# A change to a kernel

A Trainium2 kernel in Tile for eight cores. Each change is traced through the code before it is run; then its result is given, and at the end why.

## The inputs

From the reference program:

~~~python
kernel_name = 'mk_xattn_ffn_d1_seqx_r8_068f8f'
~~~

The reference program's inputs, by name, type and shape, before any split over the cores:

~~~text
x: bfloat16 [8, 128, 512]
ctx_4096: bfloat16 [8, 128, 512]
L0_xattn_Wq: bfloat16 [512, 4096]
L0_xattn_Wk: bfloat16 [512, 512]
L0_xattn_Wv: bfloat16 [512, 512]
L0_xattn_Wo: bfloat16 [4096, 512]
L0_ffn_w_gate: bfloat16 [1376, 512]
L0_ffn_w_up: bfloat16 [1376, 512]
L0_ffn_w_down: bfloat16 [512, 1376]
~~~

## The kernel

This version passes the check below. Parts that the changes do not touch are left out, as marked.

~~~python
from concourse import mybir
from concourse.masks import make_identity
F32 = mybir.dt.float32
BF16 = mybir.dt.bfloat16
U16 = mybir.dt.uint16
I16 = mybir.dt.int16
ALU = mybir.AluOpType
ACTF = mybir.ActivationFunctionType
AX = mybir.AxisListType
H = 512
I_ALL = 1376
IS = I_ALL // 8
NCH = 11
WGU = 4 * 2 * IS
WDC = NCH * 64
QMAX = 65535.0
MAGIC = 12582912.0
EPS = 1e-5
ATT_SCALE = 1.0 / (128.0 ** 0.5)
def input_shard_spec():
    ax = ("core_a", "core_b", "hbm")
    return {
        "x": (ax, None, None),
        "ctx_4096": (ax, None, None),
        "L0_ffn_w_gate": (ax, None),
        "L0_ffn_w_up": (ax, None),
        "L0_ffn_w_down": (ax, None),
    }
def kernel(tc, ins, outs):
    nc = tc.nc
    groups = [list(range(8))]
    out = outs[0]
    with (
        tc.sbuf_pool(name="const", bufs=1) as cst,
        tc.sbuf_pool(name="big", bufs=1) as big,
# ... lines 36 to 42 stand in the diff
        ct = big.tile([128, H], BF16, name="ct")
        wk = big.tile([128, 4, 512], BF16, name="wk")
        wv = big.tile([128, 4, 512], BF16, name="wv")
        wq = [big.tile([128, 4, 1024], BF16, name=f"wq{g}") for g in range(4)]
        wo = [big.tile([128, 8, 512], BF16, name=f"wo{g}") for g in range(4)]
        wgu_n = big.tile([128, 3, 512], BF16, name="wgu_n")
        wd_n = big.tile([128, 768], BF16, name="wd_n")
        nc.vector.memset(wgu_n[:, 2, :], 0.0)
        nc.vector.memset(wd_n[64:128, 608:768], 0.0)
        kview = ins["L0_xattn_Wk"][:, :].rearrange("(c p) n -> p c n", p=128)
        vview = ins["L0_xattn_Wv"][:, :].rearrange("(c p) n -> p c n", p=128)
        qview = ins["L0_xattn_Wq"][:, :].rearrange("(c p) n -> p c n", p=128)
        oview = ins["L0_xattn_Wo"][:, :].rearrange("(h p) n -> p h n", p=128)
        wg_d, wu_d, wd_d = ins["L0_ffn_w_gate"], ins["L0_ffn_w_up"], ins["L0_ffn_w_down"]
        nc.sync.dma_start(out=xt[:], in_=ins["x"][0])
        nc.scalar.dma_start(out=ct[:], in_=ins["ctx_4096"][0])
        nc.sync.dma_start(out=wk[:], in_=kview)
        nc.scalar.dma_start(out=wq[0][:, :, 0:512], in_=qview[:, :, 0:512])
        nc.sync.dma_start(out=wv[:], in_=vview)
        nc.scalar.dma_start(out=wq[0][:, :, 512:1024], in_=qview[:, :, 512:1024])
        nc.sync.dma_start(out=wgu_n[:, 0, :], in_=wg_d[0:128, :])
        nc.sync.dma_start(out=wgu_n[:, 1, :], in_=wu_d[0:128, :])
        nc.sync.dma_start(out=wgu_n[0:44, 2, :], in_=wg_d[128:IS, :])
        nc.sync.dma_start(out=wgu_n[64:108, 2, :], in_=wu_d[128:IS, :])
        nc.sync.dma_start(out=wd_n[0:64, :], in_=wd_d[:, 0:768])
        nc.sync.dma_start(out=wd_n[64:128, 0:608], in_=wd_d[:, 768:I_ALL])
        for g in range(3):
            nc.sync.dma_start(out=wq[g + 1][:], in_=qview[:, :, (g + 1) * 1024:(g + 2) * 1024])
            nc.sync.dma_start(out=wo[g][:], in_=oview[:, g * 8:g * 8 + 8, :])
# ... lines 72 to 93 stand in the diff
            rstd = cst.tile([128, 1], F32, name=f"rstd{tag}")
            nc.vector.bn_stats(st6[:], src)
            nc.vector.bn_aggr(mv[:], st6[:])
            ve = cst.tile([128, 1], F32, name=f"ve{tag}")
            nc.vector.tensor_scalar(ve[:], mv[:, 1:2], EPS, None, ALU.add)
            nc.gpsimd.tensor_tensor(rstd[:], ve[:], nhalf[:], ALU.pow)
# ... lines 100 to 110 stand in the diff
                tc.psum_pool(name="ptr", bufs=2) as ptr,
                tc.psum_pool(name="pmm", bufs=2) as pmm,
                tc.psum_pool(name="psc", bufs=3) as psc,
            ):
                hsT = big.tile([128, 4, 256], BF16, name="hsT")
                tps = ptr.tile([128, 8, 128], BF16, name="tps")
                for c in range(4):
                    nc.tensor.transpose(tps[:, c, :], ct[:, c * 128:(c + 1) * 128], identb[:])
                mv, rstd = ln_stats(xt[:], "a")
                nc.vector.tensor_copy(hsT[:, :, 0:128], tps[:, 0:4, :])
                xn = big.tile([128, H], BF16, name="xn")
                nc.vector.tensor_scalar(xn[:], xt[:], mv[:, 0:1], rstd[:], ALU.subtract, ALU.mult)
                tps = ptr.tile([128, 8, 128], BF16, name="tps")
                for c in range(4):
                    nc.tensor.transpose(tps[:, c, :], xn[:, c * 128:(c + 1) * 128], identb[:])
                nc.vector.tensor_copy(hsT[:, :, 128:256], tps[:, 0:4, :])
                kT = big.tile([128, 4, 256], BF16, name="kT")
                vt = big.tile([128, 2, 512], BF16, name="vt")
                for half in range(2):
                    ps = pmm.tile([128, 512], F32, name="mm")
                    for j in range(2):
                        kvh = half * 2 + j
                        for c in range(4):
                            nc.tensor.matmul(
                                ps[:, j * 256:(j + 1) * 256],
                                lhsT=wk[:, c, kvh * 128:(kvh + 1) * 128],
                                rhs=hsT[:, c, :], start=c == 0, stop=c == 3)
                    nc.scalar.copy(kT[:, half * 2:half * 2 + 2, :].rearrange("p a b -> p (a b)"), ps[:])
                def v_proj(t):
                    ps = pmm.tile([128, 512], F32, name="mm")
                    for c in range(4):
                        nc.tensor.matmul(ps[:], lhsT=hsT[:, c, t * 128:(t + 1) * 128],
                                         rhs=wv[:, c, :], start=c == 0, stop=c == 3)
                    nc.scalar.copy(vt[:, t, :], ps[:])
                acc = pacc.tile([128, 512], F32, name="acc")
                nc.tensor.matmul(acc[:], lhsT=identb[:], rhs=xt[:], start=True, stop=False)
                def q_proj(i):
                    qT = att.tile([128, 4, 128], BF16, name="qT", bufs=3)
                    g, b = divmod(i, 2)
                    ps = pmm.tile([128, 512], F32, name="mm")
                    for j in range(4):
                        hh = b * 4 + j
                        for c in range(4):
                            nc.tensor.matmul(
                                ps[:, j * 128:(j + 1) * 128],
                                lhsT=wq[g][:, c, hh * 128:(hh + 1) * 128],
                                rhs=hsT[:, c, 128:256], start=c == 0, stop=c == 3)
                    nc.scalar.activation(qT[:].rearrange("p a b -> p (a b)"), ps[:], ACTF.Copy, scale=ATT_SCALE)
                    return qT
                def scores(i, qT):
                    g = i // 2
                    P = att.tile([128, 4, 256], BF16, name="P", bufs=3)
                    nm = att.tile([128, 4], F32, name="nm", bufs=3)
                    rs = att.tile([128, 4], F32, name="rs", bufs=3)
                    ri = att.tile([128, 4], F32, name="ri", bufs=3)
                    Pn = att.tile([128, 4, 256], BF16, name="Pn", bufs=3)
                    sss = []
                    for b in range(2):
                        ss = psc.tile([128, 2, 256], F32, name="ss")
                        sss.append(ss)
                        for j in range(2):
                            nc.tensor.matmul(ss[:, j, :], lhsT=qT[:, b * 2 + j, :], rhs=kT[:, g, :],
                                             start=True, stop=True)
                        nc.vector.tensor_reduce(nm[:, b * 2:b * 2 + 2], ss[:], AX.X, ALU.max, negate=True)
                    for b in range(2):
                        for j in range(2):
                            h = b * 2 + j
                            nc.scalar.activation(P[:, h, :], sss[b][:, j, :], ACTF.Exp,
                                                 bias=nm[:, h:h + 1], accum_out=rs[:, h:h + 1])
                    def fin():
                        for b in range(2):
                            nc.vector.reciprocal(ri[:, b * 2:b * 2 + 2], rs[:, b * 2:b * 2 + 2])
                            for j in range(2):
                                h = b * 2 + j
                                nc.gpsimd.tensor_scalar(Pn[:, h, :], P[:, h, :], ri[:, h:h + 1], 1.0,
                                                        ALU.mult, ALU.mult)
                        return Pn
                    return fin
                def p_tr(Pn):
                    tps = ptr.tile([128, 8, 128], BF16, name="tps")
# ... lines 191 to 211 left out
                def quant_a(k, lo, w):
# ... lines 213 to 220 left out
                    q3 = qi[:].rearrange("p (n b) -> p n b", b=32)
                    f3 = wf[:].rearrange("p (n b) -> p n b", b=32)
                    nc.vector.tensor_reduce(am[:], s3, AX.X, ALU.max, apply_absolute_value=True)
                    nc.vector.tensor_scalar(sc[:], am[:], 1.0 / 7.0, 1e-12, ALU.mult, ALU.max)
                    nc.vector.reciprocal(iv[:], sc[:])
                    nc.vector.tensor_tensor(q3, s3, iv[:].unsqueeze(2).broadcast_to([128, nb, 32]), ALU.mult)
                    nc.vector.tensor_scalar(qi[:], qi[:], -8.0, 7.0, ALU.max, ALU.min)
                    nc.gpsimd.tensor_tensor(f3, q3, sc[:].unsqueeze(2).broadcast_to([128, nb, 32]), ALU.mult)
                    qw[k] = wf
                d4 = wsend[:, 0:WGU].rearrange("p (c f) -> p c f", c=4)
                d3 = wsend[:, WGU:].rearrange("p (c f) -> p c f", c=NCH)
                def quant_b(k):
                    wf = qw[k]
                    tps = ptr.tile([128, 8, 128], BF16, name="tps")
                    for c in range(4 if k < 3 else 6):
                        nc.tensor.transpose(tps[:, c, :], wf[:, c * 128:(c + 1) * 128], identb[:])
                    if k < 2:
                        nc.vector.tensor_copy(d4[:, :, k * IS:k * IS + 128], tps[:, 0:4, :])
                    elif k == 2:
                        nc.vector.tensor_copy(d4[:, :, 128:IS], tps[:, 0:4, 0:44])
                        nc.vector.tensor_copy(d4[:, :, IS + 128:2 * IS], tps[:, 0:4, 64:108])
                    else:
                        nc.vector.tensor_copy(d3[:, 0:6, :], tps[:, 0:6, 0:64])
                        nc.vector.tensor_copy(d3[:, 6:11, :], tps[:, 0:5, 64:128])
                qTs, fin, Pn, oT = {}, {}, {}, None
                qTs[0] = q_proj(0)
                v_proj(0)
                fin[0] = scores(0, qTs[0])
                v_proj(1)
                qTs[1] = q_proj(1)
                quant_a(0, 0, 512)
                fin[1] = scores(1, qTs[1])
                Pn[0] = fin[0]()
                quant_a(1, 512, 512)
                for i in range(8):
                    if i + 2 < 8:
                        qTs[i + 2] = q_proj(i + 2)
                    pT = p_tr(Pn[i])
                    if i + 1 < 8:
                        Pn[i + 1] = fin[i + 1]()
                    if oT is not None:
                        wo_mm(i - 1, oT)
                    if i + 2 < 8:
                        fin[i + 2] = scores(i + 2, qTs[i + 2])
                    oT = pv(i, pT)
                    if i < 2:
                        quant_a(i + 2, 1024 if i == 0 else 0, 512 if i == 0 else 768)
                    if i < 2:
                        quant_b(i)
                    if i in (2, 3):
                        quant_b(i)
                    if i == 3:
                        inc_g = cc.remote_dma_broadcast_einops(wall[:], wsend[:], remote_sem=sem_w,
                                                               repeat="R p f -> S p R f")
                wo_mm(7, oT)
                cc.wait_inc(sem_w, inc_g, acquire=[wall[:]])
                x1 = big.tile([128, H], F32, name="x1")
                mv, rstd = ln_stats(acc[:], "b")
                rm = cst.tile([128, 2], F32, name="rm")
                nc.vector.tensor_reduce(rm[:, 0:1], acc[:], AX.X, ALU.max)
                nc.vector.tensor_reduce(rm[:, 1:2], acc[:], AX.X, ALU.min, negate=True)
                st0 = cst.tile([128, 2], F32, name="st0")
                nc.vector.tensor_scalar(st0[:, 0:1], rm[:, 0:1], mv[:, 0:1], rstd[:], ALU.subtract, ALU.mult)
                nc.vector.tensor_scalar(st0[:, 1:2], rm[:, 1:2], mv[:, 0:1], rstd[:], ALU.add, ALU.mult)
                hn = big.tile([128, H], F32, name="hn")
                nc.vector.tensor_scalar(hn[:], acc[:], mv[:, 0:1], rstd[:], ALU.subtract, ALU.mult)
                nc.scalar.copy(x1[:], acc[:])
                wm = pmm.tile([128, 512], F32, name="mm")
                for _ in range(9):
                    nc.tensor.matmul(wm[:], lhsT=identb[:], rhs=wv[:, 0, :], start=True, stop=True)
            with (
                tc.sbuf_pool(name="ffn", bufs=1) as ffn,
                tc.psum_pool(name="pgu", bufs=1, reuse_waits="tile") as pgu,
            ):
                ub = [pgu.tile([128, 512], F32, name=f"ub{r}") for r in range(4)]
                gb = [pgu.tile([128, 512], F32, name=f"gb{r}") for r in range(4)]
                wscr = [3]
                def warm(n, w=512):
                    for _ in range(n):
                        nc.tensor.matmul(ub[wscr[0]][:, 0:w], lhsT=identb[:], rhs=wv[:, 0, 0:w], start=True, stop=True)
                CW = 2 * IS
                def small(n, tag):
                    return ffn.tile([128, n], F32, name=tag)
# ... lines 304 to 312 stand in the diff
                        k, n = self.k, self.n
                        loc = ffn.tile([n, 1], F32, name=f"loc{k}")
                        nc.vector.tensor_reduce(loc[:], self.pt, AX.X, ALU.max)
# ... lines 316 to 331 stand in the diff
                        zq = ffn.tile([128, 1], U16, name=f"zq{k}")
                        nc.vector.reciprocal(rec[:], self.pb[:, 0:1])
                        nc.vector.scalar_tensor_tensor(zq[:], rec[:], floor, self.pb[:, 1:2], ALU.min, ALU.mult)
                        if sign is None:
                            nc.vector.tensor_scalar(inv[:], rec[:], floor, None, ALU.min)
                        else:
                            nc.vector.tensor_scalar(inv[:], rec[:], floor, sign, ALU.min, ALU.mult)
                        nc.vector.tensor_copy(zp[:], zq[:])
                        if neg:
                            nzp = small(1, f"nzp{k}")
                            nc.vector.tensor_scalar(nzp[:], zq[:], -1.0, None, ALU.mult)
                            return inv, zp, nzp
                        return inv, zp
                e0 = Exch(0, 2)
                e0.transpose(st0[:])
                e0.send()
                warm(4)
                e0.gather()
                warm(3)
                inv0, zp0 = e0.params(1e12)
                hq = ffn.tile([128, H], U16, name="hq")
                hb = ffn.tile([128, H], BF16, name="hb")
                hT = ffn.tile([128, 4, 128], BF16, name="hT")
                for hf in range(2):
                    sl = slice(hf * 256, hf * 256 + 256)
                    nc.vector.tensor_scalar(hq[:, sl], hn[:, sl], inv0[:], zp0[:], ALU.mult, ALU.add)
                    nc.vector.tensor_scalar(hb[:, sl], hq[:, sl], zp0[:], None, ALU.subtract)
                    tb = ub[hf][:].bitcast(BF16)
                    for c in range(2):
                        nc.tensor.transpose(tb[:, c * 128:(c + 1) * 128],
                                            hb[:, hf * 256 + c * 128:hf * 256 + (c + 1) * 128], identb[:])
                    nc.scalar.copy(hT[:, 2 * hf:2 * hf + 2, :].rearrange("p a b -> p (a b)"), tb[:, 0:256])
                s0, hsh, F1 = small(1, "s0"), small(1, "hsh"), small(1, "F1")
# ... lines 365 to 498 stand in the diff
                nc.vector.memset(ob[:, I_ALL:], 0.0)
                e3.gather()
                warm(3)
                inv3, zp3 = e3.params(F3[:])
                s3 = small(1, "s3")
                oT2 = ffn.tile([128, NCH, 128], BF16, name="oT2")
                dn = [ub[0][:, 0:256], ub[1][:, 0:256]]
                def down(hf, c):
                    nc.tensor.matmul(dn[hf].rearrange("p (a b) -> p a b", a=4), lhsT=oT2[:, c, :],
                                     rhs=wall[:, 4 * hf:4 * hf + 4, WGU + c * 64:WGU + (c + 1) * 64],
                                     start=c == 0, stop=c == NCH - 1)
# ... lines 510 to 520 stand in the diff
                        nc.tensor.transpose(tb[:, (c - lo) * 128:(c - lo + 1) * 128],
                                            ob[:, c * 128:(c + 1) * 128], identb[:])
                    nc.scalar.copy(oT2[:, lo:hi, :].rearrange("p a b -> p (a b)"), tb[:, 0:(hi - lo) * 128])
# ... lines 524 to 532 stand in the diff
                    sl = slice(hf * 256, hf * 256 + 256)
                    nc.vector.scalar_tensor_tensor(osend[hf][:], dn[hf], s3[:], x1[:, sl], ALU.mult, ALU.add)
                    inc = cc.remote_dma_broadcast_einops(oall[hf][:], osend[hf][:], remote_sem=sem_o[hf],
                                                         repeat="R p f -> S p R f")
                    cc.wait_inc(sem_o[hf], inc, acquire=[oall[hf][:]])
        ov = out[:, :, :].rearrange("r p f -> p r f")
        nc.sync.dma_start(out=ov[:, :, 0:256], in_=oall[0][:])
        nc.scalar.dma_start(out=ov[:, :, 256:512], in_=oall[1][:])
~~~

## The check

Each version is built for the chip and then run in the instruction-level simulator with its race detector on. The run must end, and the outputs must be finite and agree with the reference within bounds. A version can fail by a data race, a semaphore race, a deadlock, NaN or inf, wrong values, a read of memory that it has not written, or a refusal by the build. The simulator fills memory that was never written with NaN and refuses most reads of bytes that still belong to an earlier tile. Tile gives a tile its slot at its first write; tiles of one tag take their slots in the order in which the code first writes them, while other ready work may be reordered; a deadlock over slots is found when the kernel is built. The race detector takes semaphore waits and drains, with what follows from them, as order. Queue order serves between TensorE's matmuls and transposes, except in the row-tile case below; on another engine it does not order a compute instruction's write after an earlier compute instruction's read, whatever the distance. It also counts as data races, when nothing orders them, two engines on one PSUM bank and 32-partition quadrant, reads included; two matmuls from different row tiles of one tiling mode into one bank and quadrant; and two Pool instructions in which different Q7 cores both read or both write the same 16 partitions, the cores being counted from each operand's start partition. A wait on an engine's compute instruction covers its earlier compute instructions. Most reads of SBUF or PSUM bytes last written under another tensor's name are refused, padding included.

## Change 1, to the kernel above

~~~diff
--- before.py
+++ after.py
@@ -36,7 +36,7 @@
     ):
         wsend = big.tile([128, WGU + WDC], BF16, name="wsend")
         wall = big.tile([128, 8, WGU + WDC], BF16, name="wall")
-        rx = [big.tile([n, 9, 1], F32, name=f"rx{i}") for i, n in enumerate((2, 2, 2, 1, 2))]
+        rx = [big.tile([n, 9, 1], F32, name=f"rx{i}") for i, n in enumerate((2, 2, 3, 2))]
         osend = [big.tile([128, H // 2], BF16, name=f"osend{i}") for i in range(2)]
         oall = [big.tile([128, 8, H // 2], BF16, name=f"oall{i}") for i in range(2)]
         xt = big.tile([128, H], BF16, name="xt")
@@ -72,22 +72,19 @@
         nc.sync.dma_start(out=wo[3][:], in_=oview[:, 24:32, :])
         identb = cst.tile([128, 128], BF16, name="identb")
         identf = cst.tile([128, 128], F32, name="identf")
-        ones = cst.tile([2, 128], F32, name="ones")
-        mask2 = cst.tile([2, 2], F32, name="mask2")
-        mask1 = cst.tile([1, 2], F32, name="mask1")
-        vec2 = cst.tile([1, 2], F32, name="vec2")
+        mask2 = cst.tile([2, 3], F32, name="mask2")
+        mask3 = cst.tile([3, 3], F32, name="mask3")
         nhalf = cst.tile([128, 1], F32, name="nhalf")
         make_identity(nc, identb[:])
         make_identity(nc, identf[:])
-        nc.vector.memset(ones[:], 1.0)
         nc.vector.memset(nhalf[:], -0.5)
         for r in rx:
             nc.vector.memset(r[:, 8, :], 0.0)
         nc.vector.memset(mask2[:, 0:1], 1.0 / QMAX)
-        nc.vector.memset(mask1[:, 0:1], 1.0 / QMAX)
-        nc.vector.memset(mask1[:, 1:2], 1.0)
-        nc.vector.memset(vec2[:], 0.0)
         nc.vector.tensor_copy(mask2[:, 1:2], identf[0:2, 1:2])
+        nc.vector.tensor_copy(mask2[:, 2:3], identf[0:2, 0:1])
+        nc.vector.tensor_scalar(mask3[:, 0:1], identf[0:3, 2:3], -1.0 / QMAX, 1.0 / QMAX, ALU.mult, ALU.add)
+        nc.vector.tensor_copy(mask3[:, 1:3], identf[0:3, 1:3])
         def ln_stats(src, tag):
             st6 = cst.tile([128, 6], F32, name=f"st6{tag}")
             mv = cst.tile([128, 2], F32, name=f"mv{tag}")
@@ -100,11 +97,11 @@
             return mv, rstd
         with tc.manual_schedule(), tc.collective(
             replica_groups=groups,
-            sems=8,
+            sems=7,
             shared_outs=[wall[:], *(r[:, 0:8, :] for r in rx), *(o[:] for o in oall)],
         ) as cc:
             sem_w, *sem_x = cc.sems
-            sem_o = sem_x[5:7]
+            sem_o = sem_x[4:6]
             with (
                 tc.sbuf_pool(name="att", bufs=2) as att,
                 tc.psum_pool(name="pacc", bufs=1) as pacc,
@@ -304,9 +301,9 @@
                 class Exch:
                     def __init__(self, k, n):
                         self.k, self.n = k, n
-                        i = (2, 0, 2, 0, 2)[k]
+                        i = (2, 0, 2, 0)[k]
                         self.pt = gb[i][0:n, 344:472]
-                        self.pb = gb[i + 1][:, 344 + 2 * k:346 + 2 * k]
+                        self.pb = gb[i + 1][:, 344 + 4 * k:347 + 4 * k]
                     def transpose(self, st):
                         nc.tensor.transpose(self.pt, st, identf[:])
                     def send(self):
@@ -316,16 +313,12 @@
                         inc = cc.remote_dma_broadcast_einops(rx[k][:, 0:8, :], loc[:], remote_sem=sem_x[k],
                                                              repeat="R p f -> S p R f")
                         cc.wait_inc(sem_x[k], inc, acquire=[rx[k][:, 0:8, :]])
-                    def gather(self, vec=None):
+                    def gather(self):
                         k, n = self.k, self.n
-                        self.gm = ffn.tile([n, 1], F32, name=f"gm{k}")
-                        nc.vector.tensor_reduce(self.gm[:], rx[k][:].rearrange("p a b -> p (a b)"), AX.X, ALU.max)
-                        self.dg = ffn.tile([n, 2], F32, name=f"dg{k}")
-                        if vec is None:
-                            nc.vector.tensor_scalar(self.dg[:], mask2[:], self.gm[:], None, ALU.mult)
-                        else:
-                            nc.vector.scalar_tensor_tensor(self.dg[:], mask1[:], self.gm[:], vec, ALU.mult, ALU.add)
-                        nc.tensor.matmul(self.pb, lhsT=ones[0:n, :], rhs=self.dg[:], start=True, stop=True)
+                        gm = ffn.tile([n, 1], F32, name=f"gm{k}")
+                        nc.vector.tensor_reduce(gm[:], rx[k][:].rearrange("p a b -> p (a b)"), AX.X, ALU.max)
+                        nc.tensor.matmul(self.pb, lhsT=gm[:].broadcast_to([n, 128]),
+                                         rhs=mask2[:] if n == 2 else mask3[:], start=True, stop=True)
                     def params(self, floor, sign=None, neg=False):
                         k = self.k
                         rec, inv, zp = small(1, f"rec{k}"), small(1, f"inv{k}"), small(1, f"zp{k}")
@@ -365,134 +358,145 @@
                 nc.vector.tensor_scalar(s0[:], e0.pb[:, 0:1], 1e-12, None, ALU.max)
                 nc.vector.tensor_scalar(hsh[:], s0[:], 0.5, None, ALU.mult)
                 nc.vector.tensor_scalar(F1[:], s0[:], 1e12, None, ALU.mult)
-                rg, ru = small(8, "rg"), small(8, "ru")
-                st1, stu = small(2, "st1"), small(2, "stu")
+                rg = small(8, "rg")
+                st1, stu, pn = small(2, "st1"), small(3, "stu"), small(3, "pn")
                 rgv = rg[:].rearrange("p (a b) -> p a b", a=2)
-                ruv = ru[:].rearrange("p (a b) -> p a b", a=2)
+                tr = ffn.tile([128, I_ALL], F32, name="tr")
+                t1 = ffn.tile([128, I_ALL], F32, name="t1")
+                junk = ffn.tile([128, CW], BF16, name="junk")
+                ue = ffn.tile([128, I_ALL], BF16, name="ue")
+                qg = ffn.tile([128, I_ALL], U16, name="qg")
+                qu = ffn.tile([128, I_ALL], U16, name="qu")
+                th = ffn.tile([128, I_ALL], F32, name="th")
+                sq = ffn.tile([128, I_ALL], U16, name="sq")
+                pp = ffn.tile([128, I_ALL], F32, name="pp")
+                uf = ffn.tile([128, I_ALL], F32, name="uf")
+                cs = [slice(j * CW, (j + 1) * CW) for j in range(4)]
                 def gu_mm(bank, j, up):
                     for c in range(4):
                         off = c * 2 * IS + up * IS
                         nc.tensor.matmul(bank[:, 0:CW].rearrange("p (a b) -> p a b", a=2), lhsT=hT[:, c, :],
                                          rhs=wall[:, 2 * j:2 * j + 2, off:off + IS], start=c == 0, stop=c == 3)
-                def mx(dst, bank, j):
-                    nc.vector.tensor_reduce(dst[:, 0, j:j + 1], bank[:, 0:CW], AX.X, ALU.max)
-                def mn(dst, bank, j):
-                    nc.vector.tensor_reduce(dst[:, 1, j:j + 1], bank[:, 0:CW], AX.X, ALU.min, negate=True)
+                def raw_sig(j):
+                    nc.scalar.activation(tr[:, cs[j]], gb[j][:, 0:CW], ACTF.Tanh, scale=hsh[:])
+                    nc.gpsimd.tensor_scalar(t1[:, cs[j]], tr[:, cs[j]], 1.0, 1.0, ALU.mult, ALU.add)
+                def u_copy(j):
+                    nc.scalar.copy(ue[:, cs[j]], ub[j][:, 0:CW])
+                def raw_min(j):
+                    nc.vector.tensor_tensor_reduce(junk[:], t1[:, cs[j]], gb[j][:, 0:CW], -1.0,
+                                                   0.0 if j == 0 else pn[:, j - 1:j], ALU.mult, ALU.max,
+                                                   pn[:, j:j + 1] if j < 3 else stu[:, 2:3])
+                def q_gate(j):
+                    nc.scalar.activation(qg[:, cs[j]], gb[j][:, 0:CW], ACTF.Identity, bias=zp1[:], scale=inv1[:])
+                def sig(j):
+                    nc.scalar.activation(th[:, cs[j]], qg[:, cs[j]], ACTF.Tanh, bias=hbias[:], scale=hs[:])
+                    nc.gpsimd.tensor_scalar(sq[:, cs[j]], th[:, cs[j]], 32768.0, 32768.0, ALU.mult, ALU.add)
+                def silu(j):
+                    nc.vector.scalar_tensor_tensor(pp[:, cs[j]], qg[:, cs[j]], zp1[:], sq[:, cs[j]],
+                                                   ALU.subtract, ALU.mult)
+                def u_fold():
+                    ops = (ALU.max, ALU.min)
+                    cur = [ue, ue]
+                    for w in (688, 344, 172):
+                        nxt = []
+                        for col, op in enumerate(ops):
+                            f = ffn.tile([128, w], BF16, name=f"f{w}{col}")
+                            nc.vector.tensor_tensor(f[:], cur[col][:, 0:w], cur[col][:, w:2 * w], op)
+                            nxt.append(f)
+                        cur = nxt
+                    for col, op in enumerate(ops):
+                        nc.vector.tensor_reduce(stu[:, col:col + 1], cur[col][:], AX.X, op, negate=col == 1)
                 for j in range(4):
                     gu_mm(gb[j], j, 0)
-                    mx(rgv, gb[j], j)
-                    mn(rgv, gb[j], j)
+                    nc.vector.tensor_reduce(rgv[:, 0, j:j + 1], gb[j][:, 0:CW], AX.X, ALU.max)
+                    nc.vector.tensor_reduce(rgv[:, 1, j:j + 1], gb[j][:, 0:CW], AX.X, ALU.min, negate=True)
+                    if j < 3:
+                        raw_sig(j)
                 nc.vector.tensor_reduce(st1[:], rgv, AX.X, ALU.max)
+                e1 = Exch(1, 2)
                 gu_mm(ub[0], 0, 1)
-                e1 = Exch(1, 2)
                 gu_mm(ub[1], 1, 1)
                 e1.transpose(st1[:])
                 gu_mm(ub[2], 2, 1)
                 gu_mm(ub[3], 3, 1)
+                u_copy(0)
+                u_copy(1)
+                raw_sig(3)
+                u_copy(2)
+                u_copy(3)
                 e1.send()
-                for j in range(2):
-                    mx(ruv, ub[j], j)
-                    mn(ruv, ub[j], j)
+                raw_min(0)
                 e1.gather()
-                mx(ruv, ub[2], 2)
+                raw_min(1)
                 inv1, zp1 = e1.params(F1[:])
-                hs, hbias = small(1, "hs"), small(1, "hbias")
+                hs, hbias, cp = small(1, "hs"), small(1, "hbias"), small(1, "cp")
                 nc.vector.tensor_scalar(hs[:], e1.pb[:, 0:1], hsh[:], 0.5e-12, ALU.mult, ALU.max)
                 nc.vector.tensor_scalar(hbias[:], zp1[:], hs[:], -1.0, ALU.mult, ALU.mult)
-                qg = ffn.tile([128, I_ALL], U16, name="qg")
-                qu = ffn.tile([128, I_ALL], U16, name="qu")
-                th = ffn.tile([128, I_ALL], F32, name="th")
-                sq = ffn.tile([128, I_ALL], U16, name="sq")
-                dd = ffn.tile([128, I_ALL], F32, name="dd")
-                pp = ffn.tile([128, I_ALL], F32, name="pp")
-                uf = ffn.tile([128, I_ALL], F32, name="uf")
-                cs = [slice(j * CW, (j + 1) * CW) for j in range(4)]
-                def q_act(dst, bank, j, inv, zp):
-                    nc.scalar.activation(dst[:, cs[j]], bank[:, 0:CW], ACTF.Identity, bias=zp[:], scale=inv[:])
-                def q_dve(dst, bank, j, inv, zp):
-                    nc.vector.tensor_scalar(dst[:, cs[j]], bank[:, 0:CW], inv[:], zp[:], ALU.mult, ALU.add)
-                q_dve(qg, gb[0], 0, inv1, zp1)
-                nzp1 = small(1, "nzp1")
-                nc.vector.tensor_scalar(nzp1[:], zp1[:], -1.0, None, ALU.mult)
-                q_act(qg, gb[1], 1, inv1, zp1)
-                q_act(qg, gb[2], 2, inv1, zp1)
-                q_dve(qg, gb[3], 3, inv1, zp1)
-                r2 = small(4, "r2")
-                st2 = small(1, "st2")
-                for j in (1, 0):
-                    nc.gpsimd.tensor_scalar(dd[:, cs[j]], qg[:, cs[j]], nzp1[:], 1.0, ALU.add, ALU.mult)
-                for j in range(4):
-                    nc.scalar.activation(th[:, cs[j]], qg[:, cs[j]], ACTF.Tanh, bias=hbias[:], scale=hs[:])
-                    nc.gpsimd.tensor_scalar(sq[:, cs[j]], th[:, cs[j]], 32768.0, 32768.0, ALU.mult, ALU.add)
-                def dd_dve(j):
-                    nc.vector.tensor_scalar(dd[:, cs[j]], qg[:, cs[j]], zp1[:], None, ALU.subtract)
-                def pp_dve(j, init, dst):
-                    nc.vector.tensor_tensor_reduce(pp[:, cs[j]], dd[:, cs[j]], sq[:, cs[j]], -1.0, init,
-                                                   ALU.mult, ALU.max, dst)
-                mn(ruv, ub[2], 2)
-                mx(ruv, ub[3], 3)
-                dd_dve(2)
-                pp_dve(0, 0.0, r2[:, 0:1])
-                mn(ruv, ub[3], 3)
-                nc.vector.tensor_reduce(stu[:], ruv, AX.X, ALU.max)
-                eu = Exch(2, 2)
+                qm = ffn.tile([128, 1], U16, name="qm")
+                tm = small(1, "tm")
+                sm = ffn.tile([128, 1], U16, name="sm")
+                pm, mxr = small(1, "pm"), small(1, "mxr")
+                nc.vector.tensor_scalar(qm[:], e1.pb[:, 2:3], inv1[:], zp1[:], ALU.mult, ALU.add)
+                raw_min(2)
+                raw_min(3)
+                q_gate(0)
+                q_gate(1)
+                sig(0)
+                sig(1)
+                q_gate(2)
+                sig(2)
+                q_gate(3)
+                sig(3)
+                nc.scalar.activation(tm[:], qm[:], ACTF.Tanh, bias=hbias[:], scale=hs[:])
+                u_fold()
+                eu = Exch(2, 3)
                 eu.transpose(stu[:])
-                pp_dve(1, 0.0, r2[:, 1:2])
-                dd_dve(3)
+                silu(0)
                 eu.send()
-                pp_dve(2, 0.0, r2[:, 2:3])
-                nc.vector.tensor_reduce(r2[:, 3:4], r2[:, 0:3], AX.X, ALU.max)
-                pp_dve(3, r2[:, 3:4], st2[:])
-                e2 = Exch(3, 1)
-                e2.transpose(st2[:])
-                e2.send()
-                qm = ffn.tile([1, 1], U16, name="qm")
-                tm = ffn.tile([1, 1], F32, name="tm")
-                sm = ffn.tile([1, 1], U16, name="sm")
-                pm = ffn.tile([1, 1], F32, name="pm")
-                nc.vector.tensor_scalar(qm[:], e1.gm[0:1, :], inv1[0:1, :], zp1[0:1, :], ALU.mult, ALU.add)
-                nc.scalar.activation(tm[:], qm[:], ACTF.Tanh, bias=hbias[0:1, :], scale=hs[0:1, :])
+                silu(1)
+                nc.vector.tensor_scalar(cp[:], hs[:], 2.0 / 65536.0, None, ALU.mult)
+                silu(2)
                 nc.vector.tensor_scalar(sm[:], tm[:], 32768.0, 32768.0, ALU.mult, ALU.add)
-                nc.vector.scalar_tensor_tensor(pm[:], qm[:], zp1[0:1, :], sm[:], ALU.subtract, ALU.mult)
-                nc.vector.tensor_scalar(vec2[:, 0:1], pm[:], 0.0, 1.0 / QMAX, ALU.max, ALU.mult)
-                cp, F2 = small(1, "cp"), small(1, "F2")
-                nc.vector.tensor_scalar(cp[:], hs[:], 2.0 / 65536.0, None, ALU.mult)
-                nc.vector.tensor_scalar(F2[:], cp[:], 1e12, None, ALU.mult)
                 eu.gather()
+                silu(3)
+                nc.vector.scalar_tensor_tensor(pm[:], qm[:], zp1[:], sm[:], ALU.subtract, ALU.mult)
+                nc.vector.tensor_scalar(mxr[:], pm[:], 0.0, cp[:], ALU.max, ALU.mult)
+                rrp, sp, recp, invp, zpp, nzpp = (small(1, t) for t in ("rrp", "sp", "recp", "invp", "zpp", "nzpp"))
+                zqp = ffn.tile([128, 1], U16, name="zqp")
+                nmr = small(1, "nmr")
+                nc.vector.tensor_scalar(rrp[:], eu.pb[:, 2:3], hsh[:], mxr[:], ALU.mult, ALU.add)
+                nc.vector.tensor_scalar(nmr[:], eu.pb[:, 2:3], hsh[:], None, ALU.mult)
+                nc.vector.tensor_scalar(sp[:], rrp[:], 1.0 / QMAX, 1e-12, ALU.mult, ALU.max)
                 invu, zpu, nzpu = eu.params(F1[:], neg=True)
-                su = small(1, "su")
-                nc.vector.tensor_scalar(su[:], eu.pb[:, 0:1], s0[:], 1e-12, ALU.mult, ALU.max)
-                for j in range(4):
-                    q_act(qu, ub[j], j, invu, zpu)
-                    nc.gpsimd.tensor_scalar(uf[:, cs[j]], qu[:, cs[j]], nzpu[:], 1.0, ALU.add, ALU.mult)
-                e2.gather(vec2[:])
-                warm(10)
-                ninv2, zp2, nzp2 = e2.params(F2[:], -1.0, neg=True)
+                nc.vector.reciprocal(recp[:], sp[:])
+                nc.vector.tensor_scalar(qu[:], ue[:], invu[:], zpu[:], ALU.mult, ALU.add)
+                nc.vector.tensor_tensor(zqp[:], nmr[:], recp[:], ALU.mult)
+                nc.vector.tensor_tensor(invp[:], recp[:], cp[:], ALU.mult)
+                nc.vector.tensor_copy(zpp[:], zqp[:])
+                nc.vector.tensor_scalar(nzpp[:], zqp[:], -1.0, None, ALU.mult)
+                su, co, F3 = small(1, "su"), small(1, "co"), small(1, "F3")
                 q2 = ffn.tile([128, I_ALL], U16, name="q2")
                 d2 = ffn.tile([128, I_ALL], F32, name="d2")
                 oo = ffn.tile([128, I_ALL], F32, name="oo")
-                nc.vector.tensor_scalar(q2[:, cs[0]], pp[:, cs[0]], ninv2[:], zp2[:], ALU.mult, ALU.add)
-                for j in range(1, 4):
-                    nc.scalar.activation(q2[:, cs[j]], pp[:, cs[j]], ACTF.Identity, bias=zp2[:], scale=ninv2[:])
-                    nc.gpsimd.tensor_scalar(d2[:, cs[j]], q2[:, cs[j]], nzp2[:], 1.0, ALU.add, ALU.mult)
                 r3 = small(8, "r3")
                 r3v = r3[:].rearrange("p (a b) -> p a b", a=2)
                 st3 = small(2, "st3")
-                nc.vector.scalar_tensor_tensor(oo[:, cs[0]], q2[:, cs[0]], zp2[:], uf[:, cs[0]], ALU.subtract, ALU.mult)
-                nc.vector.tensor_reduce(r3v[:, 0, 0:1], oo[:, cs[0]], AX.X, ALU.max)
                 for j in range(4):
-                    if j > 0:
-                        nc.vector.tensor_tensor_reduce(oo[:, cs[j]], d2[:, cs[j]], uf[:, cs[j]], 1.0, 0.0,
-                                                       ALU.mult, ALU.max, r3v[:, 0, j:j + 1])
+                    nc.scalar.activation(q2[:, cs[j]], pp[:, cs[j]], ACTF.Identity, bias=zpp[:], scale=invp[:])
+                    nc.gpsimd.tensor_scalar(uf[:, cs[j]], qu[:, cs[j]], nzpu[:], 1.0, ALU.add, ALU.mult)
+                    nc.gpsimd.tensor_scalar(d2[:, cs[j]], q2[:, cs[j]], nzpp[:], 1.0, ALU.add, ALU.mult)
+                warm(13)
+                for j in range(4):
+                    nc.vector.tensor_tensor_reduce(oo[:, cs[j]], d2[:, cs[j]], uf[:, cs[j]], 1.0, 0.0,
+                                                   ALU.mult, ALU.max, r3v[:, 0, j:j + 1])
                     nc.vector.tensor_reduce(r3v[:, 1, j:j + 1], oo[:, cs[j]], AX.X, ALU.min, negate=True)
                 nc.vector.tensor_reduce(st3[:], r3v, AX.X, ALU.max)
-                e3 = Exch(4, 2)
+                e3 = Exch(3, 2)
                 e3.transpose(st3[:])
                 e3.send()
                 warm(4)
-                s2, co, F3 = small(1, "s2"), small(1, "co"), small(1, "F3")
-                nc.vector.tensor_scalar(s2[:], e2.pb[:, 0:1], cp[:], 1e-12, ALU.mult, ALU.max)
-                nc.vector.tensor_tensor(co[:], s2[:], su[:], ALU.mult)
+                nc.vector.tensor_scalar(su[:], eu.pb[:, 0:1], s0[:], 1e-12, ALU.mult, ALU.max)
+                nc.vector.tensor_tensor(co[:], sp[:], su[:], ALU.mult)
                 nc.vector.tensor_scalar(F3[:], co[:], 1e12, None, ALU.mult)
                 q3 = ffn.tile([128, I_ALL], U16, name="q3")
                 ob = ffn.tile([128, NCH * 128], BF16, name="ob")
@@ -510,11 +514,16 @@
                 chunks = [(0, 2), (2, 5), (5, 8), (8, 11)]
                 tbs = [ub[2], ub[3], gb[0], gb[1]]
                 nc.vector.tensor_scalar(q3[:, cs[0]], oo[:, cs[0]], inv3[:], zp3[:], ALU.mult, ALU.add)
-                nc.scalar.activation(q3[:, cs[3]], oo[:, cs[3]], ACTF.Identity, bias=zp3[:], scale=inv3[:])
-                nc.gpsimd.tensor_scalar(q3[:, cs[2]], oo[:, cs[2]], inv3[:], zp3[:], ALU.mult, ALU.add)
-                nc.vector.tensor_scalar(q3[:, cs[1]], oo[:, cs[1]], inv3[:], zp3[:], ALU.mult, ALU.add)
+                nc.gpsimd.tensor_scalar(q3[:, cs[1]], oo[:, cs[1]], inv3[:], zp3[:], ALU.mult, ALU.add)
+                nc.scalar.activation(q3[:, cs[2]], oo[:, cs[2]], ACTF.Identity, bias=zp3[:], scale=inv3[:])
+                def ob_dve(j):
+                    nc.vector.tensor_scalar(ob[:, cs[j]], q3[:, cs[j]], zp3[:], None, ALU.subtract)
+                ob_dve(0)
+                ob_dve(1)
+                nc.vector.tensor_scalar(q3[:, cs[3]], oo[:, cs[3]], inv3[:], zp3[:], ALU.mult, ALU.add)
+                ob_dve(2)
+                ob_dve(3)
                 for j in range(4):
-                    nc.vector.tensor_scalar(ob[:, cs[j]], q3[:, cs[j]], zp3[:], None, ALU.subtract)
                     lo, hi = chunks[j]
                     tb = tbs[j][:].bitcast(BF16)
                     for c in range(lo, hi):
@@ -524,9 +533,12 @@
                     if j > 0:
                         for c in range(*chunks[j - 1]):
                             down(0, c)
+                    if j > 1:
+                        for c in range(*chunks[j - 2]):
+                            down(1, c)
                 for c in range(8, 11):
                     down(0, c)
-                for c in range(NCH):
+                for c in range(5, 11):
                     down(1, c)
                 nc.vector.tensor_scalar(s3[:], e3.pb[:, 0:1], co[:], 1e-12, ALU.mult, ALU.max)
                 for hf in range(2):
~~~

### Trace

1. The hunks, in order.
- Hunk 1: `rx` goes from five tiles (2,2,2,1,2 partitions) to four (2,2,3,2).
- Hunk 2: `ones`, `mask1` and `vec2` go; `mask2` becomes [2,3] and `mask3` [3,3] is new.
- Hunk 3: `sems` goes from 8 to 7, and `sem_o = sem_x[4:6]`.
- Hunk 4: `Exch` uses index tuple `(2, 0, 2, 0)` and `pb` at columns 344+4k to 347+4k.
- Hunk 5: `gather` puts `gm` broadcast as lhsT against a mask.
- Hunk 6: the FFN middle is rewritten. The exchange for the silu range is folded into `eu`, with new tiles `tr`, `t1`, `junk`, `ue`, `pn` and the folds.
- Hunk 7: the engines for `q3` change, and `ob_dve` is hoisted.
- Hunk 8: `down(1, c)` is interleaved.

2. Semaphores. `sem_w, *sem_x = cc.sems` with 7 gives six in `sem_x`. Exchanges k=0..3 take `sem_x[0..3]` and the outputs take `sem_x[4]` and `sem_x[5]`. `e0`, `e1`, `eu`, `e3` have k = 0, 1, 2, 3, one send each, so no semaphore serves two sends. `shared_outs` is 1+4+2 = 7 entries. `rx[2]` has 3 partitions and `loc2` is [3,1], so shapes match. Remote sends with 3 partitions are new. The Trainium skill counts completion as the full increment whatever number of engines takes part, so 3 partitions need no other wait.

3. Masks.
- `mask2`: column 0 is 1/QMAX, column 1 is identf column 1 = [0,1], column 2 is identf column 0 = [1,0]. All three are written.
- `mask3`: column 0 is identf column 2 times -1/Q plus 1/Q = [1/Q,1/Q,0]; columns 1 and 2 are [0,1,0] and [0,0,1].
- The result [128,3] is therefore (range/Q, -min, max) for n=2 and (range/Q, -min, third statistic) for n=3.

Does any reader still expect the old layout? `params` reads columns 0 and 1 only, which agree. `qm` reads `e1.pb[:, 2:3]`, the global max of g. `rrp` and `nmr` read `eu.pb[:, 2:3]`, the third statistic. All agree.

4. Is the broadcast lhsT legal? `gm` [n,1] becomes [n,128] with element step 0 along the partition, and dim 0 still steps one row. It is fp32 against an fp32 mask, K is 2 or 3, and the output is [128,3] fp32 in one bank. Nothing printed refuses it.

5. PSUM placement. `pt` is `gb[2]` for k=0,2 and `gb[0]` for k=1,3, columns 344:472. `pb` is `gb[3]` columns 344:347 and 352:355, and `gb[1]` columns 348:351 and 356:359. The gate products take columns 0:344, so there is no overlap. Each matmul with `start=True` clears bits over its bank, but every earlier group there is closed, and the PSUM page of the Trainium skill says data stays. `su` reads `eu.pb` late; `gb[3]` has no later writer. `s3` reads `gb[1]` column 356 after transposes that write 384 BF16, that is fp32 columns 0 to 191. That is intact.

6. Does `warm` destroy u? It writes `ub[3]`. `u_copy(3)` has read `ub[3]` into `ue` before `warm(13)`, and `qu` now comes from `ue`. Closed by `nc.vector.tensor_scalar(qu[:], ue[:], ...)`.

7. `raw_min`. The first trip j=0 has init 0.0 and writes `pn[:, 0:1]`; j=1 reads it and writes column 1; j=2 writes column 2; j=3 reads column 2 and writes `stu[:, 2:3]`. Inputs are `t1` in SBUF and one PSUM bank, so only one tensor comes from PSUM. An AP as init stood in the old `pp_dve(3, r2[:, 3:4], ...)` too. `t1` is written by `raw_sig(0..3)`, all issued earlier. `junk` is BF16 but the accumulator output is F32 and the operation is max, so nothing is summed at low precision.

8. ACT and DVE both read `gb[j]` (`raw_sig` beside the reduces, `q_gate` beside `raw_min`). Is that a bank conflict? These are accesses to one tile, and Tile serializes two engines on one bank of one tensor. It closes.

9. `u_fold`. w=688 reads `ue` 0:688 and 688:1376; w=344 reads a 688-wide tile; w=172 a 344-wide one. The last reduce fills `stu` columns 0 and 1 (min negated). Tile names are distinct (`f6880` to `f1721`). All three columns exist before `eu.transpose(stu[:])`.

10. Arithmetic. t1·g·`hsh` = (1+tanh)·g·s0/2, which is silu, so `nmr` is the negated minimum, floored at 0. `cp`·pp is silu after quantization, and `pp` is now positive where it used to carry -1. `invp = recp*cp` and `q2 = pp*invp + zpp` therefore have the right sign; `d2` subtracts `zpp`; `co = sp*su` matches. The minimum comes from unquantized g. Silu is flat there, so the difference is a fraction of one step, plus rounding of the zero point. A value just under 0 can reach the U16 cast, but the old zero point was rounded too. u is now rounded to BF16 before quantization, comparable with the rounding already in `hb` and `ob`. No large error follows.

11. Order and deadlock. Program order is kept: `sig(0..3)` precede `eu.send`, `silu(3)` after `eu.gather` needs only `sq`, and `stu` depends on nothing issued after the send. No cycle appears, even if the exchange waits hold the Pool queue.

12. Tail. `q3` slices 0 and 3 are written by DVE, 1 by Pool, 2 by ACT, each before its `ob_dve`. `down(1)` runs c=0..1 at j=2, 2..4 at j=3, then 5..10: eleven in order, start at 0, stop at 10. `dn[0]` and `dn[1]` are `ub[0]` and `ub[1]`, separate banks, so interleaved groups do not clear each other. `oT2` chunk j-2 is copied before use.

13. Space, in bytes per partition with padding to 32.
- const: 1184.
- big: 127296 up to `wd_n`, plus 11264 for `hsT`, `xn`, `kT`, `vt`, `x1`, `hn` = 138560.
- ffn: `hq`, `hb`, `hT` 3072; seven F32 tiles of 5504 = 38528; six 16-bit tiles of 2752 = 16512; `junk` 704; folds 4864; `ob` and `oT2` 5632; 54 small tiles 1728; total 71040.

The sum is 210784 against about 208 KiB, leaving about 2,000. The pool for the tiles in the left-out `quant_a` lines is not visible; in `att`, which is closed before `ffn`, they do not add. On the printed lines it fits.

14. Weighing. No race, stale read or wrong index was found. The riskiest new access is `raw_min` reading `gb[j]` beside ACT, closed by bank-level order within one tile. What remains is the thin SBUF margin and the new operand forms (step-0 lhsT, BF16 `junk`, a 3-partition send). The forecast is a pass, with a build refusal as the main alternative.

Verdict before the run: it passes the check (chance of passing: 77 in 100).

### Result

The version passed the check.

## Why change 1 passed

A near version deadlocked:

~~~text
concourse.bass_interp.DeadlockException: Deadlock detected!
Tile nzp2_1051 (needed by I-1072, InstTensorScalarPtr from kernel.py::472) is waiting for a slot of tag 'nzp2' (without tag= or offset=, a tile's tag is its name) of pool 'ffn' (bufs=1); all of that tag's slots are held by nzp2_1062.
If the tiles on a line above must be live at the same time, raise bufs= for their tag or give some of them another tag.
Core 0, ins I-1073, InstTensorScalarPtr from kernel.py::395 deadlocked waiting for instruction I-1072, InstTensorScalarPtr from kernel.py::472 to start in instruction I-1073
[cut]
~~~

From that version to this one (the hunks that bear on the fault; 3 others are left out):

~~~diff
--- before.py
+++ after.py
@@ -435,41 +438,41 @@
                 pm, mxr = small(1, "pm"), small(1, "mxr")
                 nc.vector.tensor_scalar(qm[:], e1.pb[:, 2:3], inv1[:], zp1[:], ALU.mult, ALU.add)
+                raw_min(2)
+                raw_min(3)
                 q_gate(0)
                 q_gate(1)
                 sig(0)
                 sig(1)
-                nc.scalar.activation(tm[:], qm[:], ACTF.Tanh, bias=hbias[:], scale=hs[:])
                 q_gate(2)
                 sig(2)
                 q_gate(3)
                 sig(3)
-                raw_min(3)
-                u_fold(0, ALU.max)
-                u_fold(1, ALU.min)
+                nc.scalar.activation(tm[:], qm[:], ACTF.Tanh, bias=hbias[:], scale=hs[:])
+                u_fold()
                 eu = Exch(2, 3)
                 eu.transpose(stu[:])
                 silu(0)
                 eu.send()
+                silu(1)
+                nc.vector.tensor_scalar(cp[:], hs[:], 2.0 / 65536.0, None, ALU.mult)
+                silu(2)
                 nc.vector.tensor_scalar(sm[:], tm[:], 32768.0, 32768.0, ALU.mult, ALU.add)
-                nc.vector.tensor_scalar(cp[:], hs[:], 2.0 / 65536.0, None, ALU.mult)
+                eu.gather()
+                silu(3)
                 nc.vector.scalar_tensor_tensor(pm[:], qm[:], zp1[:], sm[:], ALU.subtract, ALU.mult)
                 nc.vector.tensor_scalar(mxr[:], pm[:], 0.0, cp[:], ALU.max, ALU.mult)
-                silu(1)
-                eu.gather()
-                silu(2)
-                rr2, s2, rec2, inv2, zp2, nzp2 = (small(1, t) for t in ("rr2", "s2", "rec2", "inv2", "zp2", "nzp2"))
-                zq2 = ffn.tile([128, 1], U16, name="zq2")
-                nc.vector.tensor_scalar(rr2[:], eu.pb[:, 2:3], hsh[:], mxr[:], ALU.mult, ALU.add)
+                rrp, sp, recp, invp, zpp, nzpp = (small(1, t) for t in ("rrp", "sp", "recp", "invp", "zpp", "nzpp"))
+                zqp = ffn.tile([128, 1], U16, name="zqp")
+                nmr = small(1, "nmr")
+                nc.vector.tensor_scalar(rrp[:], eu.pb[:, 2:3], hsh[:], mxr[:], ALU.mult, ALU.add)
+                nc.vector.tensor_scalar(nmr[:], eu.pb[:, 2:3], hsh[:], None, ALU.mult)
+                nc.vector.tensor_scalar(sp[:], rrp[:], 1.0 / QMAX, 1e-12, ALU.mult, ALU.max)
                 invu, zpu, nzpu = eu.params(F1[:], neg=True)
-                nc.vector.tensor_scalar(s2[:], rr2[:], 1.0 / QMAX, 1e-12, ALU.mult, ALU.max)
-                nmr = small(1, "nmr")
-                nc.vector.tensor_scalar(nmr[:], eu.pb[:, 2:3], hsh[:], None, ALU.mult)
-                nc.vector.reciprocal(rec2[:], s2[:])
+                nc.vector.reciprocal(recp[:], sp[:])
                 nc.vector.tensor_scalar(qu[:], ue[:], invu[:], zpu[:], ALU.mult, ALU.add)
-                nc.vector.tensor_tensor(zq2[:], nmr[:], rec2[:], ALU.mult)
-                nc.vector.tensor_tensor(inv2[:], rec2[:], cp[:], ALU.mult)
-                nc.vector.tensor_copy(zp2[:], zq2[:])
-                nc.vector.tensor_scalar(nzp2[:], zq2[:], -1.0, None, ALU.mult)
-                silu(3)
+                nc.vector.tensor_tensor(zqp[:], nmr[:], recp[:], ALU.mult)
+                nc.vector.tensor_tensor(invp[:], recp[:], cp[:], ALU.mult)
+                nc.vector.tensor_copy(zpp[:], zqp[:])
+                nc.vector.tensor_scalar(nzpp[:], zqp[:], -1.0, None, ALU.mult)
                 su, co, F3 = small(1, "su"), small(1, "co"), small(1, "F3")
                 q2 = ffn.tile([128, I_ALL], U16, name="q2")
@@ -480,8 +483,8 @@
                 st3 = small(2, "st3")
                 for j in range(4):
-                    nc.scalar.activation(q2[:, cs[j]], pp[:, cs[j]], ACTF.Identity, bias=zp2[:], scale=inv2[:])
+                    nc.scalar.activation(q2[:, cs[j]], pp[:, cs[j]], ACTF.Identity, bias=zpp[:], scale=invp[:])
                     nc.gpsimd.tensor_scalar(uf[:, cs[j]], qu[:, cs[j]], nzpu[:], 1.0, ALU.add, ALU.mult)
-                    nc.gpsimd.tensor_scalar(d2[:, cs[j]], q2[:, cs[j]], nzp2[:], 1.0, ALU.add, ALU.mult)
-                warm(10)
+                    nc.gpsimd.tensor_scalar(d2[:, cs[j]], q2[:, cs[j]], nzpp[:], 1.0, ALU.add, ALU.mult)
+                warm(13)
                 for j in range(4):
                     nc.vector.tensor_tensor_reduce(oo[:, cs[j]], d2[:, cs[j]], uf[:, cs[j]], 1.0, 0.0,
~~~

It holds because every tile of pool `ffn` that is live together has its own name. Without `tag=` or `offset=` a tile's tag is its name, and `bufs=1` gives each tag one slot; the message states this rule.

The riskiest place is `eu.params(F1[:], neg=True)`. `Exch(2, 3)` has k=2, so it makes `rec2`, `inv2`, `zp2`, `zq2` and `nzp2`. The near version gave the silu scalars those same five names. There `params` writes its `nzp2` first and returns it as `nzpu`, which the `uf` lines read in every pass of the Pool loop. The second `nzp2` must be written before the first `d2`, but the slot frees only after the last `uf`. On Pool, `uf` of passes 1 to 3 stands behind `d2` of pass 0. Hence "Tile nzp2_1051 ... held by nzp2_1062", with I-1073, `silu(3)`, stuck behind I-1072. The other four pairs have their first tile's readers issued before the second write.

The line `("rrp", "sp", "recp", "invp", "zpp", "nzpp")` with `zqp` removes the sharing; no printed explicit name equals one that `params` builds. The near cycle was found while building, so nothing reached a chip.

The trace in hindsight. The forecast was right. No single step decided it: steps 2 to 13 close the layout, bank, order and space questions, but the risk shown by the near run, a tag shared with `params`, was not examined. Step 9 compares only the fold names, and step 11 finds no cycle without looking at slots.

Step 11 is false in "needs only `sq`": `silu` also reads `qg` and `zp1`, both written earlier, so its finding survives.

Step 13 recounts to 210784, leaving about 2,000. It left the tiles of `quant_a` unseen; the pass settles that doubt, and those over the step-0 lhsT, BF16 `junk` and the 3-partition send, for the build and the simulator. Step 10 estimated its error sizes; the pass shows them within bounds.

To carry over. When a change names new tiles in a `bufs=1` pool, compare them with names that helpers build from an index, such as `f"nzp{k}"`, and check whether the first tile's last reader is queued behind a reader of the second.
